# A change to a kernel

A Trainium2 kernel in raw Bass. Each change is traced through the code before it is run; then its result is given, and at the end why.

## The inputs

From the reference program:

~~~python
kernel_name = 'mk_recurrent_d2_jaxref_r8_8e54d6'
~~~

The reference program's inputs, by name, type and shape:

~~~text
L0_attn_x: float32 [4, 512, 128]
L0_attn_w_q: float32 [128, 128]
L0_attn_b_q: float32 [128]
L0_attn_w_k: float32 [128, 128]
L0_attn_b_k: float32 [128]
L0_attn_w_v: float32 [128, 32]
L0_attn_b_v: float32 [32]
L0_attn_rms_q_w: float32 [8]
L0_attn_rms_k_w: float32 [8]
L0_attn_w_o: float32 [128, 128]
L0_attn_b_o: float32 [128]
L0_ffn_gate_w: float32 [128, 8]
L0_ffn_gate_b: float32 [8]
L0_ffn_w1: float32 [8, 128, 512]
L0_ffn_b1: float32 [8, 512]
L0_ffn_w2: float32 [8, 512, 128]
L0_ffn_b2: float32 [8, 128]
L1_attn_ln1_g: float32 [128]
L1_attn_ln1_b: float32 [128]
L1_attn_wq: float32 [128, 128]
L1_attn_bq: float32 [128]
L1_attn_wk: float32 [128, 128]
L1_attn_bk: float32 [128]
L1_attn_wv: float32 [128, 128]
L1_attn_bv: float32 [128]
L1_attn_wproj: float32 [128, 128]
L1_attn_bproj: float32 [128]
L1_attn_ln2_g: float32 [128]
L1_attn_ln2_b: float32 [128]
L1_attn_w1: float32 [128, 512]
L1_attn_b1: float32 [512]
L1_attn_w2: float32 [512, 128]
L1_attn_b2: float32 [128]
L1_ffn_gate_w: float32 [8, 128]
L1_ffn_gate_b: float32 [8]
L1_ffn_expert_bias: float32 [8]
L1_ffn_w1: float32 [8, 128, 512]
L1_ffn_b1: float32 [8, 512]
L1_ffn_w2: float32 [8, 512, 128]
L1_ffn_b2: float32 [8, 128]
~~~

## The kernel

This version passes the check below. Parts that the changes do not touch are left out, as marked.

~~~python
from contextlib import ExitStack
import concourse.bass as bass
import numpy as np
from concourse import mybir
F32 = mybir.dt.float32
BF16 = mybir.dt.bfloat16
ALU = mybir.AluOpType
ACT = mybir.ActivationFunctionType
AX = mybir.AxisListType
P = 128
D = 128
B, T = 4, 512
NT = T // P
NTT = B * NT
H, HD = 16, 8
NU = T // 64
# ... lines 17 to 24 stand in the diff
SPLIT = 6 * HD
BIG = 1e10
LN_EPS = 1e-5
RMS_EPS = 1.1920929e-07
BLOBS = {
    "first": (("ident", P), ("L0_wqk", 2 * P), ("sel", 64), ("L0_gw", NE), ("L0_bqk", 2), ("L0_rms", 2)),
    "second": (("iota8", NTT * NE), ("cnst", 2 * P + NTT + NXT + NE + NE * NE), ("L0_gb", NE), ("L0_wv", 32), ("L0_bv", 32),
               ("L0_wo", D), ("L0_bo", D), ("tab", 12)),
    "third": (("L1_wqk", 2 * P), ("L1_wv", D), ("L1_wo", D), ("L1_bo", D), ("L1_gw", NE), ("L1_gb", NE), ("L1_eb", NE),
              ("L1_mw1", DF), ("L1_mw2", DF), ("L1_mb2", D), ("L1_bqk", 2), ("L1_bv", 1), ("L1_mb1", FC), ("L1_ln", 4)),
# ... lines 35 to 41 left out
GROUP_AT = [at(1, 4), at(1, 6), at(1, 8), at(1, 10), at(2, 1), at(2, 3), at(2, 5), at(2, 7), at(2, 9), at(3, 0), at(3, 2), at(3, 4),
            at(7, 2), at(7, 4), at(7, 6), at(7, 8), at(7, 10), at(8, 1), at(8, 3), at(8, 5), at(8, 7), at(8, 9), at(9, 0), at(9, 2)]
GROUP = {s: g for g, s in enumerate(GROUP_AT)}
# ... lines 45 to 47 left out
JOIN = {s: c for c, s in enumerate(JOIN_AT)}
PROJECT_AT = [at(4, 5), at(5, 1), at(6, 0), at(7, 0)]
ROUTE_AT = at(6, 6)
class Steps:
    def __init__(self, eng, sem):
        self.eng, self.sem, self.n = eng, sem, 0
    def __call__(self, ins):
        self.n += 1
        ins.then_inc(self.sem, 1)
        self.eng.wait_ge(self.sem, self.n)
# ... lines 58 to 60 left out
    def meet(self):
        self.eng.wait_ge(self.sem, self.n)
class Bank:
    def __init__(self):
        self.held = None
    def take(self, eng, freed_by, count):
        if self.held is not None:
            eng.wait_ge(*self.held)
        self.held = (freed_by, count)
def flat(t):
    return t[:, :, :].rearrange("p n e -> p (n e)")
def block_kernel(nc, a, out, dbg):
    with ExitStack() as ctx:
        def sb(name, shape, dt=F32):
            return ctx.enter_context(nc.sbuf_tensor(name, shape, dt))
        def sem(name):
            return ctx.enter_context(nc.semaphore(name))
        ps_score = ctx.enter_context(nc.psum_tensor("ps_score", [P, 2, 1024], F32))
        ps_turn = ctx.enter_context(nc.psum_tensor("ps_turn", [P, 2, 512], F32))
        ps_proj = ctx.enter_context(nc.psum_tensor("ps_proj", [P, 2, 512], F32))
        SLOT = [ps_score[:, n, :] for n in range(2)]
        EX, ED, CT, M = ps_turn[:, 0, :], ps_turn[:, 1, :], ps_proj[:, 0, :], ps_proj[:, 1, :]
        blob = {}
        W = {}
        for name, fields in BLOBS.items():
            dt = BF16 if name in ("masks", "edges") else F32
            blob[name] = sb(name, [P, sum(n for _, n in fields)], dt)
            lo = 0
            for field, n in fields:
                W[field] = blob[name][:, lo:lo + n]
                lo += n
# ... lines 92 to 100 left out
        tile_no = W["cnst"][:, P + NTT:P + NTT + NXT]
        tile_before = W["cnst"][:, P + NTT + NXT:2 * P + NTT + NXT]
# ... lines 103 to 112 left out
        moe = sb("moe", [P, NTT * D])
# ... lines 114 to 174 left out
        wblock = sb("wblock", [P, WS, WB])
        w1, b1s = wblock[:, :, 0:DF], wblock[:, :, DF:DF + FC]
        w2, b2r = wblock[:, :, DF + FC:2 * DF + FC], wblock[:, :, 2 * DF + FC:WB]
        hT = xn[:, 0:2 * T].rearrange("p (n k) -> p n k", n=2)
        xg = sb("xg", [P, WS, D])
        xgT = sb("xgT", [P, 2, P])
        ys = sb("ys", [P, 4, D])
# ... lines 182 to 190 left out
        reached = left[:, 2 * P:2 * P + NXT * NE].rearrange("p (j e) -> p j e", e=NE)
        expertf = sb("expertf", [P, NXT])
        expert = sb("expert", [P, NXT], mybir.dt.int32)
        sorted_x = nc.dram_tensor("sorted_x", (NXT * P, D), F32, kind="Internal").ap()
        sorted_y = nc.dram_tensor("sorted_y", (NXT * P, D), F32, kind="Internal").ap()
# ... lines 196 to 207 left out
        hidden = q2raw[:, :].rearrange("p (c n) -> p c n", c=FC)
# ... lines 209 to 211 left out
        for p in PERIODS:
            for k in range(STEPS):
# ... lines 214 to 219 left out
                if 0 <= p - 7 < B and k in (6, 7):
                    UNITS.append(("up", 1, p - 7, k - 6))
        PLACE = {unit: n % 2 for n, unit in enumerate(UNITS)}
# ... lines 223 to 227 left out
        made = sem("constants_made")
        filled = sem("filled")
# ... lines 230 to 250 left out
        stored = sem("stored")
        def pack(eng, dst, parts, terms, done, n, loaded):
            for s in range(3):
                eng.wait_ge(done, n + s + 1)
                for m, part in enumerate(terms):
                    if part == s:
                        for par in range(2):
                            r = 64 * par + HD * m
                            eng.dma_start(dst[r:r + HD, :, :], parts[64 * par:64 * par + 64, s, :]).then_inc(loaded, 16)
# ... lines 260 to 264 left out
            nc.vector.tensor_copy(parts[:, 1, :], left_).then_inc(done, 1)
            dv.wait_ge(done, n + 2)
            nc.vector.tensor_tensor(parts[:, 2, :], left_, parts[:, 1, :], ALU.subtract).then_inc(done, 1)
# ... lines 268 to 348 stand in the diff
            qe, ke = sem("a0_q_kept"), sem("a0_k_kept")
            vp, v = sem("a0_v_projected"), sem("a0_v_kept")
            ss, mean = sem("a0_squares_summed"), sem("a0_mean_square")
# ... lines 352 to 358 left out
            sc1, th, sum, mx = sem("a0_scores"), sem("a0_tanh"), sem("a0_tanh_summed"), sem("a0_max")
# ... lines 360 to 379 left out
        class Mlp:
            var, rstd, h = sem("m_var"), sem("m_rstd"), sem("m_h")
            tr, hT, up, act = sem("m_turned"), sem("m_turned_kept"), sem("m_up"), sem("m_hidden")
# ... lines 383 to 393 left out
        def halves(m, w):
            lo = 64 * m + 32 * w
            return ((0, lo, 64),) if lo + 64 <= T else ((0, lo, 32), (32, 0, 32))
        def tensor_program(te):
            misc, exb, edb = Bank(), Bank(), Bank()
            slots = [Bank() for n in range(2)]
            def turn_norm(L, c):
                n = B * L + c
                te.wait_ge((n_xn, n_xr)[L], NT * (c + 1))
                edb.take(te, n_xT, n + 1)
                src = (xn[:, c * T:(c + 1) * T], xraw)[L]
                for t in range(NT):
                    ins = te.transpose(ED[:, t * P:(t + 1) * P], src[:, t * D:(t + 1) * D], ident)
                ins.then_inc(n_tr, 1)
            def gates(L, c):
                te.wait_ge(n_xT, B * L + c + 1)
                if L == 1 and c == 0:
                    exb.take(te, n_gate, 2)
                for t in range(NT):
                    o = (CT, EX)[L][:, (c * NT + t) * NE:(c * NT + t + 1) * NE]
                    ins = te.matmul(o, (xnT, xrT)[L][:, (c * NT + t) * P:(c * NT + t + 1) * P], W[f"L{L}_gw"], start=True, stop=True)
                ins.then_inc(n_gp, 1)
            def count_routes(L):
                te.wait_ge(r_pick, L + 1)
                edb.take(te, r_pos, L + 1)
                one = flat(pick8b)
                te.matmul(ED[:, 0:P], one, ones[:, :], start=True, stop=True).then_inc(r_tot, 1)
            def count_earlier(L):
                one = flat(pick8b)
                te.wait_ge(r_totk, L + 1)
                te.matmul(ED[:, P:2 * P], earlier, one, start=True, stop=False)
                te.matmul(ED[:, P:2 * P], totals, tile_before, start=False, stop=True)
                te.matmul(ED[:, 2 * P:2 * P + NE], totals, tile_sum, start=True, stop=True).then_inc(r_cnt, 1)
            def project0(b, z):
                if b == 0 and z == 0:
                    te.wait_ge(n_xT, 1)
                if b == 0 and z == 1:
                    exb.take(te, f.ke, 1)
                    bank = EX
                else:
                    misc.take(te, (f.qe, f.ke)[z], b + 1)
                    bank = M
# ... lines 436 to 463 left out
            def scores0(b, n):
# ... lines 465 to 472 left out
                bank = [SLOT[place][:, 512 * par:512 * par + 512] for par in range(2)]
# ... lines 474 to 492 left out
            def inverse_sum(b):
                te.wait_ge(f.inv, b + 1)
                misc.take(te, f.sinv, b + 1)
                te.matmul(M[:, 0:NT * H], ones[:, :], inv[:, :, :].rearrange("p t h -> p (t h)"), start=True, stop=True).then_inc(f.tot, 1)
            def turn_fitness(b):
                te.wait_ge(f.fit, 2 * b + 2)
                misc.take(te, f.fTs, b + 1)
                te.transpose(M[:, 0:P], fitshift[:, :], ident).then_inc(f.fT, 1)
# ... lines 501 to 506 left out
            def logits0(b, u):
# ... lines 508 to 513 left out
                bank = [SLOT[place][:, 512 * par:512 * par + 512] for par in range(2)]
# ... lines 515 to 573 left out
            def out_bias():
                te.wait_ge(g1.folded, 1)
                misc.take(te, g1.bo, 1)
                te.matmul(M[:, 0:D], fold[:, 2:3].broadcast_to([P, P]), W["L1_wo"], start=True, stop=True).then_inc(g1.fold, 1)
# ... lines 578 to 584 left out
            def values1(b, c):
                misc.take(te, g1.v, 4 * b + 2 * c + 2)
                for m in range(4):
                    lo = b * T + 64 * (4 * c + m)
# ... lines 589 to 596 left out
            def scores1(b, m):
# ... lines 598 to 604 left out
                bank = [SLOT[place][:, 512 * par:512 * par + 512] for par in range(2)]
# ... lines 606 to 625 left out
            def logits1(b, m):
# ... lines 627 to 632 left out
                bank = [SLOT[place][:, 512 * par:512 * par + 512] for par in range(2)]
# ... lines 634 to 663 left out
            def mlp_turn(c):
                te.wait_ge(m1.h, NT * (c + 1))
                misc.take(te, m1.hT, c + 1)
# ... lines 667 to 669 left out
            def mlp_up(c, half):
                place = PLACE["up", 1, c, half]
                te.wait_ge(m1.hT, c + 1)
                slots[place].take(te, m1.act, FC * c + 2 * half + 2)
                for n in range(2):
                    ch = 2 * half + n
                    te.matmul(SLOT[place][:, n * T:(n + 1) * T], W["L1_mw1"][:, ch * P:(ch + 1) * P], hxT[:, :],
                              start=True, stop=True).then_inc(m1.up, 1)
            def mlp_down(c):
                te.wait_ge(m1.act, FC * (c + 1))
                misc.take(te, m1.out, c + 1)
                if c == B - 1:
                    exb.take(te, m1.out, c + 1)
                for t in range(NT):
                    o = (EX if c == B - 1 and t >= 2 else M)[:, t * D:(t + 1) * D]
                    for ch in range(FC):
                        ins = te.matmul(o, hidden[:, ch, t * P:(t + 1) * P],
                                        W["L1_mw2"][:, ch * D:(ch + 1) * D], start=(ch == 0), stop=(ch == FC - 1))
                    if t % 2 == 1:
                        ins.then_inc(m1.dn, 1)
            te.wait_ge(in_["first"], 16)
# ... lines 691 to 707 left out
            for p in PERIODS:
                b0, b1, c = p - 1, p - 5, p - 7
                for k in range(STEPS):
# ... lines 711 to 723 left out
                    if 0 <= b0 - 2 < B and k < 2:
                        project_out(f, 0, b0 - 2, 2 + k)
                    if 0 <= b1 - 1 < B and u == 6:
# ... lines 727 to 743 stand in the diff
                        scores1(b1, k)
                    if k == 0:
                        if 0 <= b0 - 2 < B:
# ... lines 747 to 767 left out
                    if s == ROUTE_AT + 2:
                        count_earlier(1)
                    if 0 <= b1 < B and k in (2, 4):
# ... lines 771 to 776 stand in the diff
                        if k in (6, 7):
                            mlp_up(c, k - 6)
                        if k == 9:
# ... lines 780 to 797 left out
        def scalar_program(ac):
            def keep_turned(L, c):
                n = B * L + c
                ac.wait_ge(n_tr, n + 1)
                nc.scalar.activation((xnT, xrT)[L][:, c * T:(c + 1) * T], ED, ACT.Copy).then_inc(n_xT, 1)
            def keep_in0(b, z):
                ac.wait_ge((f.qp, f.kp)[z], b + 1)
                if b == 0 and z == 0:
                    ac.wait_ge(in_["first"], 16)
# ... lines 807 to 810 left out
                bank = EX if b == 0 and z == 1 else M
                nc.scalar.activation((q32, k32)[z][:, :], bank, ACT.Identity, bias=W["L0_bqk"][:, z:z + 1])
                nc.scalar.activation((sqq, sqk)[z][:, :], bank, ACT.Square, bias=W["L0_bqk"][:, z:z + 1]).then_inc((f.qe, f.ke)[z], 1)
# ... lines 814 to 816 left out
            def tanh(b, n):
                i = NU * b + n
                ac.wait_ge(f.sc1, i + 1)
                if i >= 2:
                    ac.wait_ge(f.sum, i - 1)
# ... lines 822 to 830 left out
            def keep_context(s, b, t):
# ... lines 832 to 837 left out
                nc.scalar.activation(ctxT[:, :], CT, ACT.Copy).then_inc(s.ctx, 1)
            def keep_head(s, b, n):
# ... lines 840 to 845 left out
                nc.scalar.activation(headT[:, :], M[:, 0:P], ACT.Copy).then_inc(s.hTs, 1)
# ... lines 847 to 855 left out
            def keep_values1(b, c):
# ... lines 857 to 862 left out
                for w in range(2):
                    r = slice(64 * w, 64 * w + 64)
                    nc.scalar.activation(v[r, b % 2, 4 * c:4 * c + 4, :].rearrange("p m (h e) -> p m h e", e=18)[:, :, :, 9 * w:9 * w + 8],
                                         M[r, :].rearrange("p (m h e) -> p m h e", m=4, e=HD), ACT.Copy).then_inc(g1.v, 1)
            def join_tanh(L, c):
# ... lines 868 to 870 left out
                nc.scalar.activation(tj if L == 0 else xrT[:, c * T:(c + 1) * T], moe[:, c * T:(c + 1) * T], ACT.Tanh, scale=(1.0, 0.5)[L]).then_inc(j_e, 1)
            def mlp_keep_turned(c):
                ac.wait_ge(m1.tr, c + 1)
                nc.scalar.activation(hxT[:, :], M, ACT.Copy).then_inc(m1.hT, 1)
            def mlp_hidden(c, half):
                if c >= 1 and half == 0:
                    ac.wait_ge(m1.dn, 2 * c)
                for n in range(2):
                    ch = 2 * half + n
                    ac.wait_ge(m1.up, FC * c + ch + 1)
                    nc.scalar.activation(hidden[:, ch, :], SLOT[PLACE["up", 1, c, half]][:, n * T:(n + 1) * T], ACT.Gelu,
# ... lines 882 to 889 left out
            for p in PERIODS:
                b0, b1, c = p - 1, p - 5, p - 7
                for k in range(STEPS):
                    s, u = at(p, k), k - 3
                    if 0 <= b0 - 1 < B and u >= 0:
                        exp(f, 0, b0 - 1, u)
                    if 0 <= b1 - 1 < B and u >= 0:
# ... lines 897 to 904 stand in the diff
                        if k < 2:
                            keep_in0(b0 + 1, k)
# ... lines 907 to 931 left out
                            keep_context(g1, b1 - 1, u // 2 - 1)
                    if 0 <= b0 - 2 < B and k == 0:
# ... lines 934 to 940 stand in the diff
                            join_tanh(1, n)
                    if k == STEPS - 1:
# ... lines 943 to 946 left out
        def vector_program(dv):
            st = Steps(dv, dve_chain)
            def norm_stats(L, c):
# ... lines 950 to 958 left out
                if L == 0:
                    nc.vector.tensor_scalar(var[:, c, 0, :], v_, LN_EPS, None, ALU.add).then_inc(n_var, 1)
                else:
                    st(nc.vector.tensor_scalar(var[:, c, 0, :], v_, LN_EPS, None, ALU.add))
                    st(nc.vector.reciprocal(lnt[:, :], var[:, c, 0, :]))
                    st(nc.vector.tensor_tensor(lnt[:, :], lnt[:, :], v_, ALU.mult))
                    nc.vector.tensor_scalar(var[:, c, 1, :], lnt[:, :], LN_EPS, None, ALU.add).then_inc(n_var, 1)
# ... lines 966 to 983 left out
            def first_best(dst, src):
                st(nc.vector.tensor_reduce(best[:, :], src, AX.X, ALU.max))
                st(nc.vector.tensor_tensor(pick8[:, :, :], src, best[:, :, None].broadcast_to([P, NTT, NE]), ALU.is_equal))
                st(nc.vector.tensor_tensor(pick8[:, :, :], pick8[:, :, :], iota8, ALU.mult))
                st(nc.vector.tensor_reduce(dst[:, :], pick8[:, :, :], AX.X, ALU.min))
            def onehot(src):
                return nc.vector.tensor_tensor(pick8b[:, :, :], iota8, src[:, :, None].broadcast_to([P, NTT, NE]), ALU.is_equal)
            def keep_gates(L):
                dv.wait_ge(n_gp, B * (L + 1))
                bank = (CT, EX)[L][:, 0:P].rearrange("p (t e) -> p t e", e=NE)
                if L == 0:
                    dv.wait_ge(in_["second"], 16)
                    nc.vector.tensor_tensor(gate[:, :, :], bank, W["L0_gb"][:, None, :].broadcast_to([P, NTT, NE]), ALU.add).then_inc(n_gate, 1)
                    dv.wait_ge(n_gate, 1)
                else:
                    nc.vector.tensor_tensor(gate[:, :, :], bank, unscale[:, :, None].broadcast_to([P, NTT, NE]), ALU.mult).then_inc(n_gate, 1)
                    dv.wait_ge(n_gate, 2)
                    st(nc.vector.tensor_tensor(gate[:, :, :], gate[:, :, :], gbe[:, None, :].broadcast_to([P, NTT, NE]), ALU.add))
            def pick_expert(L):
                first_best(pickA, gate[:, :, :])
                if L == 0:
                    st(onehot(pickA))
                    st(nc.vector.scalar_tensor_tensor(out=pick8b[:, :, :], in0=pick8b[:, :, :], scalar=-3e38, in1=gate[:, :, :],
                                                      op0=ALU.mult, op1=ALU.add))
# ... lines 1008 to 1010 left out
            def keep_totals(L):
                dv.wait_ge(r_tot, L + 1)
                nc.vector.tensor_copy(totals, ED[:, 0:P]).then_inc(r_totk, 1)
            def positions(L):
# ... lines 1015 to 1017 left out
                st(nc.vector.tensor_tensor(tiles16[:, :, :], ED[:, 2 * P:2 * P + NE, None].broadcast_to([P, NE, NTT]),
# ... lines 1019 to 1027 left out
            def tile_experts():
# ... lines 1029 to 1032 left out
                nc.vector.tensor_scalar(expert[:, :], expertf[:, :], float(NE - 1), None, ALU.min).then_inc(r_exp, 1)
            def join(L, c):
                y, s_, x_, t_ = (z[:, c * T:(c + 1) * T] for z in (moe, s_out, x, xrT))
                dv.wait_ge(j_e, B * L + c + 1)
                if L == 0:
# ... lines 1038 to 1040 left out
                    nc.vector.tensor_tensor(x_, x_, y, ALU.add).then_inc(j_x, 1)
# ... lines 1042 to 1051 left out
            def last_out():
                for h in range(2):
                    lo = (B - 1) * T + h * 2 * D
# ... lines 1055 to 1057 left out
                    nc.vector.tensor_tensor(x[:, lo:lo + 2 * D], x[:, lo:lo + 2 * D], s_out[:, lo:lo + 2 * D], ALU.add).then_inc(j_x, 1)
            def mean_square(b):
# ... lines 1060 to 1062 left out
                nc.vector.tensor_scalar(mean, M[:, 0:P], 1.0 / HD, RMS_EPS, ALU.mult, ALU.add).then_inc(f.mean, 1)
# ... lines 1064 to 1079 left out
            def reduce0(b, n):
# ... lines 1081 to 1085 left out
                nc.vector.tensor_reduce(tsum[:, t, :].rearrange("p (a r) -> p a r", a=2)[:, :, 4 * hf:4 * hf + 4],
                                        th[:, n % 2, :].rearrange("p (a j k) -> p a j k", a=2, k=P),
                                        AX.X, ALU.add).then_inc(f.sum, 1)
            def keep_values0(b):
# ... lines 1090 to 1094 left out
                nc.vector.tensor_tensor(v0[b % 2].rearrange("p u (g e) -> p u g e", e=32)[:, :, :, 0:8],
                                        M[:, 0:256].rearrange("p (u g e) -> p u g e", g=4, e=8),
                                        W["L0_bv"].rearrange("p (g e) -> p g e", e=8)[:, None, :, :].broadcast_to([P, NU, 4, 8]),
                                        ALU.add).then_inc(f.v, 1)
            def inverse(b):
                dv.wait_ge(f.sum, NU * b + NU)
# ... lines 1101 to 1103 left out
            def fitness(b):
                dv.wait_ge(f.tot, b + 1)
                nc.vector.tensor_reduce(sinv[:, :], M[:, 0:NT * H].rearrange("p (t h) -> p h t", h=H), AX.X, ALU.add).then_inc(f.sinv, 1)
                dv.wait_ge(f.sinv, b + 1)
                st(nc.vector.reciprocal(sinv[:, :], sinv[:, :]))
                f_ = fitshift[:, 0:64].rearrange("p (h t) -> p t h", t=NT)
                nc.vector.tensor_tensor(f_, inv[:, :, :], sinv[:, None, :].broadcast_to([P, NT, H]), ALU.mult).then_inc(f.fit, 1)
                dv.wait_ge(f.fit, 2 * b + 1)
                nc.vector.scalar_tensor_tensor(out=fitshift[:, 64:128].rearrange("p (h t) -> p t h", t=NT), in0=gmx[b % 2], scalar=-1.0,
                                               in1=f_, op0=ALU.mult, op1=ALU.mult).then_inc(f.fit, 1)
            def turned_fitness(b):
                dv.wait_ge(f.fT, b + 1)
                nc.vector.tensor_copy(fitT[:, :], M[:, 0:P]).then_inc(f.fTs, 1)
                if b >= 1:
                    dv.wait_ge(f.q2ld, 288 * b)
                dv.wait_ge(f.fTs, b + 1)
                split(dv, st, sh3[64:128], fitT[64:128, :], f.shpart, 3 * b)
            def fit_q(b):
                dv.wait_ge(f.spread, b + 1)
                if b == 0:
                    dv.wait_ge(r_sorted, 16 * NTT)
                nc.vector.tensor_tensor(q2f[:, :], qn[b % 2], M, ALU.mult).then_inc(f.q2, 1)
                dv.wait_ge(f.q2, b + 1)
                split(dv, st, parts2, q2f[:, :], f.q2part, 3 * b)
# ... lines 1128 to 1137 left out
            def keep_out0(b, t):
                n = NT * b + t
                dv.wait_ge(f.op, n + 1)
                nc.vector.tensor_tensor(s_out[:, n * D:(n + 1) * D], M[:, P:2 * P], W["L0_bo"], ALU.add).then_inc(f.o, 1)
# ... lines 1142 to 1149 left out
            def keep_out_bias():
                dv.wait_ge(g1.fold, 2)
                nc.vector.tensor_tensor(bout[:, :], M[:, 0:D], W["L1_bo"], ALU.add).then_inc(g1.bo, 1)
# ... lines 1153 to 1175 left out
            def blend(b, t):
# ... lines 1177 to 1181 left out
                st(nc.vector.tensor_tensor(w_, w_, tab_w[:, t, None, :].broadcast_to([P, H, 2]), ALU.mult))
                if b >= 1 and t == 0:
                    dv.wait_ge(g1.ht, NT * b)
                nc.vector.tensor_tensor(blended[:, t, :, :].rearrange("p a (h e) -> p h a e", e=HD), o[:, :, :, 0:8],
                                        w_[:, :, :, None].broadcast_to([P, H, 2, 8]), ALU.mult).then_inc(g1.bl, 1)
            def keep_out1(b, n):
# ... lines 1188 to 1191 left out
                nc.vector.tensor_tensor(s_out[:, i * D:(i + 1) * D], s_out[:, i * D:(i + 1) * D], M[:, P:2 * P], ALU.add).then_inc(g1.o, 1)
                dv.wait_ge(g1.o, NT * b + n + 1)
                st(nc.vector.bn_stats(mstats[:, TILES[n], :], s_out[:, i * D:(i + 1) * D]))
            def mlp_stats(c):
# ... lines 1196 to 1198 left out
                nc.vector.tensor_scalar(mvar[:, :], mmv[:, :, 1], LN_EPS, None, ALU.add).then_inc(m1.var, 1)
# ... lines 1200 to 1207 left out
            def mlp_out(c):
                dv.wait_ge(m1.dn, 2 * c + 2)
                dv.wait_ge(m1.b2, c + 1)
                nc.vector.tensor_tensor(s_out[:, c * T:(c + 1) * T], s_out[:, c * T:(c + 1) * T], M, ALU.add).then_inc(m1.out, 1)
            dv.wait_ge(made, 3)
# ... lines 1213 to 1217 left out
            dv.wait_ge(in_["first"], 16)
# ... lines 1219 to 1234 left out
            for p in PERIODS:
                b0, b1, c = p - 1, p - 5, p - 7
                for k in range(STEPS):
                    s, u = at(p, k), k - 3
                    if s - 1 in GROUP:
                        ex.vec_bias(dv, GROUP[s - 1])
                    if 0 <= b0 - 1 < B and u in (3, 5, 7):
# ... lines 1242 to 1247 stand in the diff
                        if k == 4:
                            rms_inverse(b0 + 1)
                        if k in (5, 6):
                            normalise(b0 + 1, k - 5)
                    if 0 <= b0 < B and k == 4:
                        keep_values0(b0)
                    for n in range(B):
                        if s - PROJECT_AT[n] in (1, 2):
# ... lines 1256 to 1266 stand in the diff
                        keep_out0(b0 - 1, u // 2 - 2)
                    if 0 <= b0 - 2 < B and k < 2:
                        keep_out0(b0 - 2, 2 + k)
                    if 0 <= b1 - 1 < B and u == 6:
# ... lines 1271 to 1278 stand in the diff
                        blend(b1 - 2, 3)
                    if 0 <= b0 < B and k < NU:
                        reduce0(b0, k)
# ... lines 1282 to 1308 left out
        def gpsimd_program(po):
            def root_norm(L, c):
                po.wait_ge(n_var, B * L + c + 1)
# ... lines 1312 to 1316 left out
            def scatter(L):
                po.wait_ge(n_xn, NTT * (L + 1))
                po.wait_ge(r_pos, L + 1)
                for t in range(NTT):
                    po.indirect_dma_start(out=sorted_x, out_offset=bass.IndirectOffsetOnAxis(ap=pos[:, t:t + 1], axis=0),
                                          in_=xn[:, t * D:(t + 1) * D], in_offset=None).then_inc(r_sorted, 16)
            def gather(L, c):
                if c == 0:
                    po.wait_ge(ex.stored, 16 * NG * (L + 1))
                for t in range(c * NT, (c + 1) * NT):
                    po.indirect_dma_start(out=moe[:, t * D:(t + 1) * D], out_offset=None, in_=sorted_y,
                                          in_offset=bass.IndirectOffsetOnAxis(ap=pos[:, t:t + 1], axis=0)).then_inc(back[c], 16)
            def residual(c):
                po.wait_ge(g1.bo, 1)
                po.wait_ge(j_x, c + 1)
                po.wait_ge(n_xn, NTT + NT * (c + 1))
                s4 = s_out[:, c * T:(c + 1) * T].rearrange("p (t d) -> p t d", d=D)
                x4 = xn[:, c * T:(c + 1) * T].rearrange("p (t d) -> p t d", d=D)
                nc.gpsimd.tensor_tensor(s4, x4, bout[:, None, :].broadcast_to([P, NT, D]), ALU.add).then_inc(g1.res, 1)
            def clear_values(z):
                if z == 0:
                    po.wait_ge(f.sc2, NU * 3)
                else:
                    po.wait_ge(f.pv, NU * B)
                po.memset(v[:, z, :, :], 0.0).then_inc(v_clear, 1)
                po.wait_ge(v_clear, 3 * z + 1)
                for w in range(2):
                    ins = po.memset(v[64 * w:64 * w + 64, z, :, :].rearrange("p u (h e) -> p u h e", e=18)[:, :, :, 9 * w + 8], 1.0)
                    ins.then_inc(v_clear, 1)
                po.wait_ge(v_clear, 3 * z + 3)
                po.sem_inc(g1.clear, 1)
            def mlp_root(c):
                po.wait_ge(m1.var, c + 1)
                nc.gpsimd.tensor_tensor(mrstd[:, :], mvar[:, :], neghalf[:, 0:NT], ALU.pow).then_inc(m1.rstd, 1)
            def mlp_bias(c):
                po.wait_ge(m1.h, NT * (c + 1))
                s4 = s_out[:, c * T:(c + 1) * T].rearrange("p (t d) -> p t d", d=D)
# ... lines 1354 to 1360 stand in the diff
            for n in range(2):
                po.memset(v0[n].rearrange("p u (g e) -> p u g e", e=32)[:, :, :, 8], 1.0).then_inc(v0_made, 1)
# ... lines 1363 to 1371 stand in the diff
            po.wait_ge(g1.folded, 1)
            ln = W["L1_ln"]
            for w_, z in ((W["L1_wqk"], 0), (W["L1_wv"], 0), (W["L1_mw1"], 2)):
                nc.gpsimd.tensor_scalar(w_, w_, ln[:, z:z + 1], None, ALU.mult).then_inc(g1.scaled, 1)
            for p in PERIODS:
                c = p - 7
                for k in range(STEPS):
                    s = at(p, k)
# ... lines 1380 to 1387 stand in the diff
                        root_norm(1, JOIN[s])
                        residual(JOIN[s])
# ... lines 1390 to 1399 left out
        def sync_program(sp):
# ... lines 1401 to 1424 left out
            def pack1(b, z):
                if b >= 1:
                    sp.wait_ge((g1.qld, g1.kld)[z], 192 * b)
                free = ((f.sc1, 24), (f.sc1, 32), (f.vp, 4), (g1.sc2, NU)) if z == 0 else \
                    ((f.sc2, 16), (f.sum, 32), (f.sc2, 32), (g1.sc2, NU))
# ... lines 1430 to 1443 left out
            load_blob("first")
# ... lines 1445 to 1457 left out
            for p in PERIODS:
                b0, b1, c = p - 1, p - 5, p - 7
                for k in range(STEPS):
# ... lines 1461 to 1466 left out
                        for par in range(2):
                            sp.dma_start(shp[64 * par + 6:64 * par + 7, :, :], a["one_row"].bitcast(BF16)).then_inc(g1.row, 16)
# ... lines 1469 to 1483 stand in the diff
                        ex.load_rows(sp, g + 2)
                    if 1 <= b0 + 1 < B and k in (6, 7):
# ... lines 1486 to 1490 left out
            for n in range(B - 1):
                sp.wait_ge(j_x, B + n + 1)
                sp.dma_start(out3[:, n * NT:(n + 1) * NT, :],
                             x[:, n * T:(n + 1) * T].rearrange("p (n d) -> p n d", d=D)).then_inc(stored, 16)
            for h in range(2):
                lo = (B - 1) * NT + 2 * h
# ... lines 1497 to 1503 stand in the diff
        @block.vector
        def _(dv):
# ... lines 1506 to 1510 left out
        def _(po):
            gpsimd_program(po)
# ... lines 1513 to 1517 left out
def shape_constants():
# ... lines 1519 to 1523 left out
    c["iota8"] = np.broadcast_to(np.arange(NE, dtype=np.float32) - 100, (P, NTT, NE)).copy()
# ... lines 1525 to 1546 left out
    for t in range(NT):
        tab[:, t] = (~pair(causal, t)).sum(1)
# ... lines 1549 to 1565 left out
    c["cnst"] = np.concatenate([np.triu(np.ones((P, P)), 1), np.tile(128.0 * np.arange(NTT), (P, 1)),
                                np.tile(1.0 * np.arange(NXT), (P, 1)),
# ... lines 1568 to 1571 left out
def laid_out(inp):
# ... lines 1573 to 1575 left out
    def rows(vec):
        return np.broadcast_to(vec[None, :], (P, vec.shape[0]))
    a["x"] = np.roll(g["L0_attn_x"], ROT, axis=1)
    for L, q, k, v, o in ((0, "w_q", "w_k", "w_v", "w_o"), (1, "wq", "wk", "wv", "wproj")):
# ... lines 1580 to 1613 left out
~~~

## The check

Each version is built for the chip and then run in the instruction-level simulator with its race detector on. The run must end, and the outputs must be finite and agree with the reference within bounds. A version can fail by a data race, a semaphore race, a deadlock, NaN or inf, wrong values, a read of memory that it has not written, or a refusal by the build. The simulator fills memory that was never written with NaN and refuses most reads of bytes that still belong to an earlier tile.

## Change 1, to the kernel above

~~~diff
--- before.py
+++ after.py
@@ -17,8 +17,8 @@
 NE, DF = 8, 512
 FC = DF // P
 WB = 2 * DF + FC + D
-NXT = NTT + NE
-NG = NXT // 2
+NXT = NTT + NE - 1
+NG = (NXT + 1) // 2
 WIN = 64
 WS = 4
 ROT = 16
@@ -268,81 +268,98 @@
         Q_TERMS, K_TERMS = (0, 0, 0, 1, 1, 2), (0, 1, 2, 0, 1, 0)
         class Experts:
             def __init__(self):
+                self.first = [sem(f"x_first_weights_in{n}") for n in range(2)]
                 self.rows_in = [sem(f"x_rows_in_ring{n}") for n in range(2)]
                 self.loaded = [sem(f"x_weights_in_ring{n}") for n in range(2)]
                 self.turned, self.kept = sem("x_turned"), sem("x_turned_kept")
                 self.up, self.biased, self.hidden = sem("x_up"), sem("x_biased"), sem("x_hidden")
-                self.down, self.y, self.y_biased = sem("x_down"), sem("x_y"), sem("x_y_biased")
+                self.down, self.y = sem("x_down"), sem("x_y")
+                self.relu = sem("x_relu")
                 self.stored = sem("x_stored")
+            def tiles(self, g):
+                return 2 if 2 * (g % NG) + 1 < NXT else 1
+            def ups(self, g):
+                return NXT * (g // NG) + 2 * (g % NG)
+            def bank_read(self, tile):
+                return (self.biased, tile) if tile <= NXT else (self.relu, FC * (tile - NXT))
+            def weights_in(self, g):
+                if g % NG < 2:
+                    return self.first[g % 2], 32 * (g // NG + 1)
+                return self.loaded[g % 2], 16 * sum(self.tiles(m) for m in range(g % 2, g + 1, 2) if m % NG >= 2)
             def load_rows(self, sp, g):
-                i = g % NG
-                sp.dma_start(xg[:, 2 * (g % 2):2 * (g % 2) + 2, :],
-                             sorted_x[2 * i * P:2 * (i + 1) * P, :].rearrange("(n p) d -> p n d", p=P)).then_inc(self.rows_in[g % 2], 16)
-            def load_weights(self, sp, g):
+                i, n = g % NG, self.tiles(g)
+                lo = 2 * (g % 2)
+                sp.dma_start(xg[:, lo:lo + n, :],
+                             sorted_x[2 * i * P:(2 * i + n) * P, :].rearrange("(n p) d -> p n d", p=P)).then_inc(self.rows_in[g % 2], 16)
+            def load_weights(self, eng, g):
                 L, i = g // NG, g % NG
-                for n in range(2):
+                for n in range(self.tiles(g)):
                     j, k = 2 * i + n, 2 * (g % 2) + n
-                    e = sp.value_load(expert[0:1, j:j + 1], min_val=0, max_val=NE - 1)
-                    sp.dma_start(wblock[:, k, :], a[f"L{L}_we"][bass.ds(e * P, P), :]).then_inc(self.loaded[g % 2], 16)
+                    e = eng.value_load(expert[0:1, j:j + 1], min_val=0, max_val=NE - 1)
+                    eng.dma_start(wblock[:, k, :], a[f"L{L}_we"][bass.ds(e * P, P), :]).then_inc(self.weights_in(g)[0], 16)
             def store(self, sp, g):
-                i = g % NG
-                sp.wait_ge(self.y_biased, g + 1)
-                sp.dma_start(sorted_y[2 * i * P:2 * (i + 1) * P, :].rearrange("(n p) d -> p n d", p=P),
-                             ys[:, 2 * (g % 2):2 * (g % 2) + 2, :]).then_inc(self.stored, 16)
+                i, n = g % NG, self.tiles(g)
+                lo = 2 * (g % 2)
+                sp.wait_ge(self.y, g + 1)
+                sp.dma_start(sorted_y[2 * i * P:(2 * i + n) * P, :].rearrange("(n p) d -> p n d", p=P),
+                             ys[:, lo:lo + n, :]).then_inc(self.stored, 16)
             def pe_turn(self, te, g, turn_bank):
                 te.wait_ge(self.rows_in[g % 2], 16 * (g // 2 + 1))
                 turn_bank.take(te, self.kept, g + 1)
-                for n in range(2):
+                for n in range(self.tiles(g)):
                     ins = te.transpose(ED[:, n * P:(n + 1) * P], xg[:, 2 * (g % 2) + n, :], ident)
                 ins.then_inc(self.turned, 1)
             def pe_up(self, te, g, up_bank, turn_bank):
                 te.wait_ge(self.kept, g + 1)
-                te.wait_ge(self.loaded[g % 2], 32 * (g // 2 + 1))
-                for n, (bank, used) in enumerate(((EX, up_bank), (ED, turn_bank))):
-                    used.take(te, self.biased, 2 * g + n + 1)
+                te.wait_ge(*self.weights_in(g))
+                for n in range(self.tiles(g)):
+                    bank, used = ((ED, turn_bank), (EX, up_bank))[n]
+                    used.take(te, *self.bank_read(self.ups(g) + n + 1))
                     for c in range(FC):
                         ins = te.matmul(bank[:, c * P:(c + 1) * P], w1[:, 2 * (g % 2) + n, c * P:(c + 1) * P], xgT[:, n, :],
                                         start=True, stop=True)
                     ins.then_inc(self.up, 1)
-            def pe_down(self, te, g, turn_bank, beside_turn):
-                te.wait_ge(self.hidden, g + 1)
-                if beside_turn:
-                    turn_bank.held = (self.y, g + 1)
+            def pe_down(self, te, g, up_bank):
+                if g < NG:
+                    te.wait_ge(self.hidden, g + 1)
                 else:
-                    turn_bank.take(te, self.y, g + 1)
-                for n in range(2):
+                    te.wait_ge(self.relu, FC * (self.ups(g) - NXT + self.tiles(g)))
+                up_bank.take(te, self.y, g + 1)
+                for n in range(self.tiles(g)):
                     for c in range(FC):
-                        ins = te.matmul(ED[:, (2 + n) * P:(3 + n) * P], hT[:, n, c * P:(c + 1) * P],
+                        ins = te.matmul(EX[:, n * P:(n + 1) * P], hT[:, n, c * P:(c + 1) * P],
                                         w2[:, 2 * (g % 2) + n, c * D:(c + 1) * D], start=(c == 0), stop=(c == FC - 1))
                 ins.then_inc(self.down, 1)
             def act_turn(self, ac, g):
                 ac.wait_ge(self.turned, g + 1)
                 if g >= 1:
-                    ac.wait_ge(self.up, 2 * g)
-                    ac.wait_ge(self.down, g)
-                nc.scalar.activation(xgT[:, :, :].rearrange("p n k -> p (n k)"), ED[:, 0:2 * P], ACT.Copy).then_inc(self.kept, 1)
+                    ac.wait_ge(self.up, self.ups(g))
+                m = self.tiles(g) * P
+                nc.scalar.activation(xgT[:, :, :].rearrange("p n k -> p (n k)")[:, 0:m], ED[:, 0:m], ACT.Copy).then_inc(self.kept, 1)
             def act_hidden(self, ac, g):
-                ac.wait_ge(self.biased, 2 * g + 2)
-                h_ = hT[:, :, :].rearrange("p n k -> p (n k)")
-                nc.scalar.activation(h_, h_, ACT.Gelu if g < NG else ACT.Relu).then_inc(self.hidden, 1)
-            def act_out(self, ac, g):
-                ac.wait_ge(self.down, g + 1)
-                if g >= 2:
-                    ac.wait_ge(self.stored, 16 * (g - 1))
-                nc.scalar.activation(ys[:, 2 * (g % 2):2 * (g % 2) + 2, :].rearrange("p n k -> p (n k)"),
-                                     ED[:, 2 * P:4 * P], ACT.Copy).then_inc(self.y, 1)
+                ac.wait_ge(self.biased, self.ups(g) + self.tiles(g))
+                h_ = hT[:, :, :].rearrange("p n k -> p (n k)")[:, 0:self.tiles(g) * FC * P]
+                nc.scalar.activation(h_, h_, ACT.Gelu).then_inc(self.hidden, 1)
             def vec_bias(self, dv, g):
-                for n, bank in enumerate((EX, ED)):
-                    dv.wait_ge(self.up, 2 * g + n + 1)
+                for n in range(self.tiles(g)):
+                    dv.wait_ge(self.up, self.ups(g) + n + 1)
                     if n == 0 and g >= 1:
                         dv.wait_ge(self.down, g)
-                    nc.vector.tensor_tensor(hT[:, n, :].rearrange("p (c k) -> p c k", c=FC), bank.rearrange("p (c k) -> p c k", c=FC),
-                                            b1s[:, 2 * (g % 2) + n, :, None].broadcast_to([P, FC, P]), ALU.add).then_inc(self.biased, 1)
-            def pool_bias(self, po, g):
-                po.wait_ge(self.y, g + 1)
-                po.wait_ge(self.loaded[g % 2], 32 * (g // 2 + 1))
-                at_ = slice(2 * (g % 2), 2 * (g % 2) + 2)
-                nc.gpsimd.tensor_tensor(ys[:, at_, :], ys[:, at_, :], b2r[:, at_, :], ALU.add).then_inc(self.y_biased, 1)
+                    bank = (ED, EX)[n]
+                    if g < NG:
+                        nc.vector.tensor_tensor(hT[:, n, :].rearrange("p (c k) -> p c k", c=FC), bank.rearrange("p (c k) -> p c k", c=FC),
+                                                b1s[:, 2 * (g % 2) + n, :, None].broadcast_to([P, FC, P]), ALU.add).then_inc(self.biased, 1)
+                    else:
+                        for c in range(FC):
+                            nc.vector.tensor_scalar(hT[:, n, c * P:(c + 1) * P], bank[:, c * P:(c + 1) * P],
+                                                    b1s[:, 2 * (g % 2) + n, c:c + 1], 0.0, ALU.add, ALU.max).then_inc(self.relu, 1)
+            def vec_out(self, dv, g):
+                dv.wait_ge(self.down, g + 1)
+                if g >= 2:
+                    dv.wait_ge(self.stored, 16 * (g - 1))
+                lo, n = 2 * (g % 2), self.tiles(g)
+                nc.vector.tensor_tensor(ys[:, lo:lo + n, :], EX[:, 0:n * P].rearrange("p (n k) -> p n k", n=n),
+                                        b2r[:, lo:lo + n, :], ALU.add).then_inc(self.y, 1)
         ex = Experts()
         class First:
             qp, kp = sem("a0_q_projected"), sem("a0_k_projected")
@@ -727,17 +744,14 @@
                         project_out(g1, 1, b1 - 1, 0)
                     if 0 <= b1 - 2 < B and k < 3:
                         project_out(g1, 1, b1 - 2, 1 + k)
-                    if 0 <= b0 < B:
-                        if k == 8:
-                            inverse_sum(b0)
-                        if k == 9:
-                            turn_fitness(b0)
+                    if 0 <= b0 < B and k == 9:
+                        turn_fitness(b0)
                     if 0 <= b1 < B and k == 8:
                         turn_max(b1)
                     if s in GROUP:
                         ex.pe_turn(te, GROUP[s], edb)
                     if s - 2 in GROUP:
-                        ex.pe_down(te, GROUP[s - 2], edb, s in GROUP)
+                        ex.pe_down(te, GROUP[s - 2], exb)
                     if 0 <= b0 < B and k < NU:
                         scores0(b0, k)
                     if 0 <= b1 < B and k < NU:
@@ -771,6 +785,8 @@
                         values1(b1, k // 2 - 1)
                     if s in GROUP:
                         ex.pe_up(te, GROUP[s], exb, edb)
+                    if 0 <= b0 < B and k == 8:
+                        inverse_sum(b0)
                     if 0 <= c < B:
                         if k == 5:
                             mlp_turn(c)
@@ -897,8 +913,6 @@
                         exp(g1, 1, b1 - 1, u)
                     if s in GROUP:
                         ex.act_turn(ac, GROUP[s])
-                    if s - 2 in GROUP:
-                        ex.act_out(ac, GROUP[s - 2])
                     if 0 <= b0 < B and k < NU:
                         tanh(b0, k)
                     if 1 <= b0 + 1 < B:
@@ -934,7 +948,7 @@
                         keep_head(f, b0 - 2, 3)
                     if 0 <= b1 - 2 < B and k in (0, 1):
                         keep_head(g1, b1 - 2, 2 + k)
-                    if s - 1 in GROUP:
+                    if s - 1 in GROUP and GROUP[s - 1] < NG:
                         ex.act_hidden(ac, GROUP[s - 1])
                     if s == at(10, 0):
                         for n in range(B):
@@ -1242,6 +1256,8 @@
                         normalise_head(b0 - 1, u // 2 - 1)
                     if 0 <= b1 - 1 < B and u in (3, 5, 7):
                         blend(b1 - 1, u // 2 - 1)
+                    if s - 2 in GROUP:
+                        ex.vec_out(dv, GROUP[s - 2])
                     if 1 <= b0 + 1 < B:
                         if k == 3:
                             mean_square(b0 + 1)
@@ -1256,11 +1272,8 @@
                             split_in(n, s - PROJECT_AT[n] - 1)
                     if 0 <= c < B - 1 and k == 10:
                         mlp_out(c)
-                    if 0 <= b0 < B:
-                        if k == 8:
-                            fitness(b0)
-                        if k == 10:
-                            fit_q(b0)
+                    if 0 <= b0 < B and k == 10:
+                        fit_q(b0)
                     if 0 <= b1 < B and k == 8:
                         shift_parts(b1)
                     if 0 <= b0 - 1 < B and u in (4, 6):
@@ -1271,8 +1284,11 @@
                         keep_out1(b1 - 1, 0)
                     if 0 <= b1 - 2 < B and k < 3:
                         keep_out1(b1 - 2, 1 + k)
-                    if 0 <= b0 < B and k == 9:
-                        turned_fitness(b0)
+                    if 0 <= b0 < B:
+                        if k == 8:
+                            fitness(b0)
+                        if k == 9:
+                            turned_fitness(b0)
                     if 0 <= b0 - 2 < B and k == 0:
                         normalise_head(b0 - 2, 3)
                     if 0 <= b1 - 2 < B and k == 0:
@@ -1354,7 +1370,7 @@
                 nc.gpsimd.tensor_tensor(s4, s4, W["L1_mb2"][:, None, :].broadcast_to([P, NT, D]), ALU.add).then_inc(m1.b2, 1)
             po.memset(neghalf[:, :], -0.5).then_inc(made, 1)
             po.memset(ones[:, :], 1.0).then_inc(made, 1)
-            po.memset(moe[:, 0:NXT // 2 * D], 0.0).then_inc(made, 1)
+            po.memset(moe[:, 0:NG * D], 0.0).then_inc(made, 1)
             for n in range(2):
                 po.memset(v0[n], 0.0).then_inc(v0_made, 1)
             po.wait_ge(v0_made, 2)
@@ -1363,9 +1379,9 @@
             po.wait_ge(made, 3)
             for c in range(B):
                 root_norm(0, c)
-            for h in range(2):
-                po.dma_start(sorted_x[h * (NXT // 2) * P:(h + 1) * (NXT // 2) * P, :].rearrange("(n p) d -> p n d", p=P),
-                             moe[:, 0:NXT // 2 * D].rearrange("p (n d) -> p n d", d=D)).then_inc(filled, 16)
+            for lo, n in ((0, NG), (NG, NXT - NG)):
+                po.dma_start(sorted_x[lo * P:(lo + n) * P, :].rearrange("(n p) d -> p n d", p=P),
+                             moe[:, 0:n * D].rearrange("p (n d) -> p n d", d=D)).then_inc(filled, 16)
             pack(po, K0[0], kh, K_TERMS, f.kpart, 0, f.kld0)
             po.wait_ge(filled, 32)
             scatter(0)
@@ -1380,8 +1396,9 @@
                     if 0 <= c < B and k == 3:
                         mlp_root(c)
                         mlp_bias(c)
-                    if s - 2 in GROUP:
-                        ex.pool_bias(po, GROUP[s - 2])
+                    if s - 2 in GROUP and GROUP[s - 2] % NG + 2 < NG:
+                        po.wait_ge(ex.y, GROUP[s - 2] + 1)
+                        ex.load_weights(po, GROUP[s - 2] + 2)
                     if s - 3 == GROUP_AT[NG - 1]:
                         gather(0, 0)
                     if s in JOIN:
@@ -1469,15 +1486,13 @@
                     if s in FIRST_LOADS:
                         L = FIRST_LOADS[s]
                         sp.wait_ge(r_exp, L + 1)
+                        for g in (NG * L, NG * L + 1):
+                            ex.load_weights(sp, g)
                         sp.wait_ge(r_sorted, 16 * NTT * (L + 1))
                         for g in (NG * L, NG * L + 1):
                             ex.load_rows(sp, g)
-                            ex.load_weights(sp, g)
-                    if s - 3 in GROUP:
-                        g = GROUP[s - 3]
-                        ex.store(sp, g)
-                        if g % NG + 2 < NG:
-                            ex.load_weights(sp, g + 2)
+                    if s - 2 in GROUP:
+                        ex.store(sp, GROUP[s - 2])
                     if s - 1 in GROUP and GROUP[s - 1] % NG + 2 < NG:
                         g = GROUP[s - 1]
                         sp.wait_ge(ex.turned, g + 1)
@@ -1497,7 +1512,7 @@
                 sp.wait_ge(j_x, 2 * B + h)
                 sp.dma_start(out3[:, lo:lo + 2, :], x[:, lo * D:(lo + 2) * D].rearrange("p (n d) -> p n d", d=D)).then_inc(stored, 16)
             sp.wait_ge(stored, 16 * (B + 1))
-            sp.wait_ge(ex.stored, 32 * NG)
+            sp.wait_ge(ex.stored, 16 * 2 * NG)
         @block.sync
         def _(sp):
             sync_program(sp)
~~~

### Trace

1. The hunks in order.
 - Constants: `NXT` 24→23, `NG` stays 12.
 - `Experts`: new semaphores `first`, `relu`; `y_biased` gone; helpers `tiles`, `ups`, `bank_read`, `weights_in`. Up tile 0 goes to ED and tile 1 to EX; down goes to EX; layer 1 Relu moves to the vector engine; `vec_out` replaces `act_out` and `pool_bias`.
 - PE loop: `inverse_sum` moves after `pe_up`; `pe_down` takes `exb`.
 - ACT loop: `act_out` gone, `act_hidden` only for `g < NG`.
 - Vector loop: `vec_out` added, `fitness` later.
 - Pool: memset and fill sizes, `load_weights` for g+2.
 - SP: first weights before the `r_sorted` wait, `store` at s-2. The last wait is the same number, 384.

2. Are 23 tiles enough? 2048 tokens (`B * T`) over 8 experts, each padded by at most 127, give (2048 + 1016)/128 = 23.9, so at most 23 whole tiles. `tile_no`, `tile_before`, `reached` and the `cnst` width all use `NXT`. The fill writes tiles 0..11 and then 12..22 from `moe[:, 0:n * D]`, with n = 12 and 11; the memset covers 12·128 columns of 2048. Two DMAs meet `filled` 32. Every row of `sorted_x` is written.

3. Counts. `tiles(g)` is 1 only for g%12 = 11 (23 < 23 is false). `ups(0)=0`, `ups(11)=22`, `ups(12)=23`, `ups(23)=45`. Layer 0 increments `up` 11·2+1 = 23 times, so `ups(12)` agrees. `biased` ends at 23. In layer 1 each tile adds 4 to `relu`: for g=12 `pe_down` waits 4·(23−23+2)=8; for g=23 it waits 4·(22+1)=92 = 23·4. `bank_read(24)` gives `(relu, 4)`, `bank_read(23)` gives `(biased, 23)`. All meet.

4. Weight semaphores. g=0,1: `first[g%2]` 32. g=12,13: 64. g=2: `loaded[0]` 32. g=11: m=3,5,7,9 give 8, m=11 gives 1, so 144. g=14: 10 from layer 0 plus 2 gives 192. Can a later DMA meet a wait meant for an earlier one? The Pool loads g+2 after `po.wait_ge(ex.y, GROUP[s - 2] + 1)`. `y` g+1 follows `down`, which follows the `weights_in(g)` wait on PE. The ring semaphore has no later load in flight at the wait, and SP and Pool increments use different semaphores.

5. `wblock` reuse. Readers of slot g are `up` (w1), bias (b1s), `down` (w2), `vec_out` (b2r). `pe_down` waits `hidden` or `relu`, hence follows the bias; `vec_out` follows `down`. `y` g+1 covers all four. For g=12 and 13 SP has passed `store(11)`, which waits `y` 12, before waiting on `r_exp` 2, whose layer 1 routing lies after `ROUTE_AT`. The first-load order against `r_sorted` matters for `xg` and `sorted_x`; `load_rows` still stands after that wait.

6. `expert` read by the Pool. The Pool has no own `r_exp` wait. `y` 1 follows `first[0]`, whose DMA SP issued after `sp.wait_ge(r_exp, L + 1)`, so the write is ordered. Does the layer 1 rewrite race with the Pool reading for g=11? That load's DMA feeds `loaded[1]` 144, then `up`, `down`, and `vec_out(11)` on the rewriting engine. Ordered. Plain dynamic loads from GpSimd are software DGE, which the Trainium skill (DMA: Bandwidth & Descriptors) lists for direct DMAs.

7. ED. `pe_turn(g)` holds `(kept, g+1)`; `pe_up` tile 0 takes it and holds `bank_read(ups+1)`; `pe_turn(g+1)` waits for that bias read. ACT reads ED for g+1 only after `turned`. The dropped `down` wait in `act_turn` protected a bank now unused by down; `xgT` is read only by up, and `ac.wait_ge(self.up, self.ups(g))` covers it.

8. EX. `pe_up(0)` tile 1 holds `(biased, 2)`; `pe_down(0)` waits that and holds `(y, 1)`; `pe_up(1)` tile 1 waits `y` 1. For g=11 tile 1 is absent, so `pe_down(11)` waits `(y, 11)`, the last EX reader. `gates(1, 0)` then waits `(y, 12)` and holds `(n_gate, 2)`, which `pe_up(12)` meets. The two down groups in EX run one after another, each complete before the next `start`; by the Trainium skill (PSUM — Partial Sum Buffer) clearing bits does not clear data, so tile 0's sum survives.

9. Does the new `y` dependency close a cycle? Groups are 2 steps apart. At (1,8) PE runs `pe_turn(2)`, `pe_down(1)`, `pe_up(2)`, `inverse_sum(0)`; vector runs `vec_out(1)`, then `fitness(0)`. `pe_up(2)` needs `y` 2, which needs `down` 2, already issued. `fitness` waits `tot` after that. Had `inverse_sum` been waited for before `vec_out`, the order would matter; it is not. At (7,6), (7,8), (7,10) `blend` precedes `vec_out` on the vector engine; its wait and the PE matmul it depends on are in left-out lines, so whether that matmul precedes `pe_up` is unseen. The printed part after `pe_up` holds only `inverse_sum` and MLP work up to another omission.

10. Bank M after the move. `inverse_sum` still takes `misc` and holds `(f.sinv, b+1)`. On the vector engine `shift_parts` and `keep_out1` need b1, live for p 5..8 or later, while b0 is live for p 1..4; `keep_out0` falls on k 7, 9, 0, 1. No printed vector read of M at k=8 contradicts the PE order.

11. `hT` and the new vector form. `vec_bias` tile 0 waits `down` g, so PE has finished with `hT`. The `tensor_scalar` has one PSUM input, an SBUF [P,1] fp32 scalar and immediate 0.0: add then max is Relu of the biased sum. `vec_out` has one PSUM and one SBUF input, the legal mix, with an SBUF output. In layer 0 ACT Gelu covers `tiles·512` columns after the full `biased` count, so the single last tile reads nothing stale.

12. `ys`. `vec_out(g)` waits `stored` 16(g−1), i.e. stores 0..g−2. Store g−1 may be in flight on the same semaphore, and the Trainium skill warns that a shared count can then be met early. The threshold and DMA engine are unchanged, and `store` now waits `y` directly, but the overlap is a remaining risk. `gather` waits 192 and 384, full totals with no later store in flight.

13. Pool progress. At (8,3) `mlp_bias` waits `m1.h` before the load for group 19; PE needs those weights at (8,5). `m1.h` comes from the vector engine, whose exact step is left out; it must precede `mlp_turn`, at k=5. `vec_out` needs `pe_down`, which PE issues before `pe_up` in that step, so nothing printed closes a cycle. Before the loop the Pool waits `g1.folded`; its producer is unseen. The old kernel had the same dependence through `y_biased`, `store` and the SP weight load, so the new route adds no edge there.

14. Weighing: every count, bank handoff and buffer reuse printed closes. Riskiest access is `vec_out` reading EX against `pe_up` of the next group, closed by `up_bank.take(te, self.y, g + 1)`. Leftover risks are a deadlock through the unseen `blend` or MLP placement and the shared `stored` count. The forecast is a pass.

Verdict before the run: it passes the check (chance of passing: 82 in 100).

### Result

The version deadlocked.

~~~text
DeadlockException: Deadlock detected!
simulate(): machine quiescent with 7 timeline(s) still parked — deadlock:
  Core 0: DVE waits for PE, PE waits for DVE.
  Core 0: DVE is stuck at I-1089 (EventSemaphore, just before kernel.py:361): x_down (Sem149) is 7 and must be >= 8. PE I-4819 (Matmult, kernel.py:330) would add 1, but comes 12 instructions after I-4805, where PE is stuck; 16 more instructions would add to it.
  Core 0: PE is stuck at I-4805 (Matmult, kernel.py:517): a0_out (Sem196) is 1 and must be >= 2. DVE I-1092 (TensorTensor, kernel.py:1155) would add 1, but comes 2 instructions after I-1089, where DVE is stuck; 14 more instructions would add to it.
  Core 0: PL is stuck at I-3291 (TensorLoad, kernel.py:298): x_y (Sem150) is 7 and must be >= 8. DVE I-1090 (TensorTensor, kernel.py:361) would add 1, but comes 1 instruction after I-1089, where DVE is stuck; 16 more instructions would add to it.
  Core 0: SP is stuck at I-270 (DMACopy, kernel.py:304): x_y (Sem150) is 7 and must be >= 8. DVE I-1090 (TensorTensor, kernel.py:361) would add 1, but comes 1 instruction after I-1089, where DVE is stuck; 16 more instructions would add to it.
  Core 0: ACT is stuck at I-2374 (EventSemaphore, just before kernel.py:338): x_turned (Sem144) is 8 and must be >= 9. PE I-4809 (Matmult, kernel.py:310) would add 1, but comes 3 instructions after I-4805, where PE is stuck; 15 more instructions would add to it.
~~~

## Trying a fix

PE, at `turn_fitness` (line 517), needs `a0_out` 2. Its DVE incrementer stands behind `vec_out(7)`, which needs `x_down` 8 from `pe_down(7)`, twelve instructions behind the stuck PE. The step is (2,9): `GROUP_AT[7]` is `at(2, 7)`, and b0 is 1. `turn_head0(0, 1)` has left bank M held until `keep_out0(0, 1)` reads it, so `misc.take` waits for that read. The change put `vec_out` before `keep_out0` on DVE; the old `act_out` ran on ACT and closed no ring. PL, SP and ACT are stuck behind this pair. PE must issue `pe_down` before it waits for M. Moving `vec_out` later would put it behind vector work whose PE producers are left out; moving `turn_fitness` just past `pe_down` leaves the M order alone. No other printed same-step M pair precedes `pe_down`.

~~~diff
--- before.py
+++ after.py
@@ -745,6 +745,4 @@
                     if 0 <= b1 - 2 < B and k < 3:
                         project_out(g1, 1, b1 - 2, 1 + k)
-                    if 0 <= b0 < B and k == 9:
-                        turn_fitness(b0)
                     if 0 <= b1 < B and k == 8:
                         turn_max(b1)
@@ -753,4 +751,6 @@
                     if s - 2 in GROUP:
                         ex.pe_down(te, GROUP[s - 2], exb)
+                    if 0 <= b0 < B and k == 9:
+                        turn_fitness(b0)
                     if 0 <= b0 < B and k < NU:
                         scores0(b0, k)
~~~

At (2,9) `pe_turn(8)` and `pe_down(7)` use ED and EX and need only earlier work, so `vec_out(7)` runs, then `keep_out0(0, 1)` frees M for `turn_fitness(1)`, and `turned_fitness(1)` follows. No semaphore count or buffer changes. Layer 0 steps up to here already ran. Left open are the layer 1 steps, where `blend` precedes `vec_out` and `turn_max` precedes `pe_down` beside left-out lines; a second deadlock or race could show there. A pass is likelier. Chance of passing: 74 in 100.

The patched version failed with a semaphore race.

~~~text
SemaphoreRace: DVE (I-1207) waits for semaphore $152 x_stored >= 160, which can be met by SP (I-302) (incremented it to 160) and also by SP (I-304) (incremented it to 176): on hardware the wait may pass after either.
~~~

### A second try, on top of the first

The deadlock of the first try is gone; the run passes (2,9) and meets the race it hid. DVE's wait for `x_stored` 160 is `vec_out(11)`, 16·(11−1), counting stores 0 to 9. SP I-302 is likely store 9, I-304 store 10, which would make 176. Store 10 waits only `y` 11, from `vec_out(10)`, which counted up to store 8, so it may run beside store 9. Earlier groups are likely spared because `load_rows(g + 1)` follows store g−2 on SP, and `pe_turn(g + 1)` sees it before `pe_down(g)`; groups 11 and 23 have no such load. The old `load_weights` on SP after `store` likely gave that order; the change moved it to Pool. Each store must follow the previous one's completion. A wait in `store` mends both groups and needs no semaphore.

~~~diff
--- before.py
+++ after.py
@@ -302,4 +302,6 @@
                 lo = 2 * (g % 2)
                 sp.wait_ge(self.y, g + 1)
+                if g >= 1:
+                    sp.wait_ge(self.stored, 16 * g)
                 sp.dma_start(sorted_y[2 * i * P:(2 * i + n) * P, :].rearrange("(n p) d -> p n d", p=P),
                              ys[:, lo:lo + n, :]).then_inc(self.stored, 16)
~~~

Store g now issues only after stores 0 to g−1 have landed, so its increment follows every increment that `vec_out(g + 1)` counts. The new wait for 16·g counts all stores issued so far, so no uncounted one can meet it. An issued store depends on nothing further, so no cycle arises, and the totals 192 and 384 stay. The open risk is layer 1, not yet simulated, where `blend` or `turn_max` beside left-out lines may deadlock. Chance of passing: 72 in 100.

The patched version passed the check.

The run passed, so both faults are gone from the simulator; the patched version was not run on a chip. It cures the race but orders more stores than needed: "Each store must follow the previous one's completion" is false: by the printed order the wait before stores 10 and 22 alone, or one semaphore per ring half, should be enough. Where successive stores could still overlap, they no longer do. The first try named only the layer 1 steps as left open, but the race stood in layer 0, at group 11. Why earlier groups escaped was not tested alone.

## Why change 1 failed

Two rules decide the case. In-order queues must not each put the awaited increment behind their own wait. Before the change ACT's `act_out` waited for `down` g+1; DVE only waited for `down` g, already issued a step earlier. The Trainium skill (PSUM — Partial Sum Buffer) gives DVE as strict FIFO and TensorE matmuls in program order, so a chip would hang too (not run).

The second rule is that, where DMAs share a semaphore, an increment which a wait for at least a count did not count is safe only when it is ordered after the wait or after the increments that were counted, unless the waiting engine has already seen the counted ones land. By the Trainium skill (DMA: Bandwidth & Descriptors) up to 16 engines add to a DMA's semaphore separately, so early engines of store 10 can fill the count while store 9 still reads `ys`. `vec_out(11)` writes that same half. Before the change, SP issued the weight load for group 11 behind store 9, and PE waited for it before `down` 12.

The trace in hindsight. Step 9 asked whether the `y` dependency closes a cycle but tested only (1,8), with `fitness(0)`, and turned to `blend`. At (1,8) `keep_out0` is not yet active. Step 10 noted "`keep_out0` falls on k 7, 9, 0, 1" and never placed those calls against `vec_out`. Step 13's conclusion that "nothing printed closes a cycle" was false: it looks at the step around (8,3) and skips `turn_fitness`, which precedes `pe_down` at k = 9 while b0 is live. Step 14's "every count, bank handoff and buffer reuse printed closes" was false too: the handoff of bank M at (2,9) does not close, nor does the reuse of `ys` at group 11.

The printed loops show both orders, `keep_out0` reads M, and `turn_fitness` takes M. Listing (2,9) on both engines would have shown the suspect pair. The body of `turn_head0`, which leaves M held for `keep_out0`, is left out; the stuck wait for `a0_out` in the message confirms that link.

Step 12 rightly suspected the shared `stored` count, and the second run bore it out. It set the risk against "The threshold and DMA engine are unchanged", but the order around the stores had changed, since the weight loads left SP. Following that order to the last group, which has no later row load behind it, would have found the race. The patched version waits for the earlier stores before each new one.

To carry over. When a wait on PE moves to another in-order engine, list every increment that now comes behind it on that engine, bank releases included, and check that PE waits for none of them before issuing the awaited matmul. When a DMA moves to another queue, check which shared counts its old place kept in order, down to the last group.
